# A change to a kernel

A Trainium2 kernel in raw Bass. Each change is traced through the code before it is run; then its result is given, and at the end why.

## The inputs

From the reference program:

~~~python
kernel_name = 'mk_dlrm_tower_d1_rec_r8_bd6c0c'
~~~

The reference program's inputs, by name, type and shape:

~~~text
dense_ctx: float32 [2048, 16]
ids: int32 [2048, 40]
tbl_0: float32 [1250, 32]
tbl_1: float32 [125000, 32]
tbl_2: float32 [125000, 32]
tbl_3: float32 [1000, 32]
tbl_4: float32 [1250, 32]
tbl_5: float32 [12500, 32]
tbl_6: float32 [12500, 32]
tbl_7: float32 [12500, 32]
tbl_8: float32 [1250, 32]
tbl_9: float32 [1250, 32]
tbl_10: float32 [12500, 32]
tbl_11: float32 [125000, 32]
tbl_12: float32 [1250, 32]
tbl_13: float32 [1000, 32]
tbl_14: float32 [1250, 32]
tbl_15: float32 [1250, 32]
tbl_16: float32 [125000, 32]
tbl_17: float32 [1000, 32]
tbl_18: float32 [1250, 32]
tbl_19: float32 [12500, 32]
tbl_20: float32 [12500, 32]
tbl_21: float32 [1000, 32]
tbl_22: float32 [12500, 32]
tbl_23: float32 [12500, 32]
tbl_24: float32 [1000, 32]
tbl_25: float32 [1250, 32]
tbl_26: float32 [1000, 32]
tbl_27: float32 [12500, 32]
tbl_28: float32 [12500, 32]
tbl_29: float32 [1250, 32]
tbl_30: float32 [12500, 32]
tbl_31: float32 [1000, 32]
tbl_32: float32 [125000, 32]
tbl_33: float32 [1250, 32]
tbl_34: float32 [1000, 32]
tbl_35: float32 [1000, 32]
tbl_36: float32 [1250, 32]
tbl_37: float32 [1250, 32]
tbl_38: float32 [1250, 32]
tbl_39: float32 [1000, 32]
W_top1: float32 [796, 512]
b_top1: float32 [512]
W_top2: float32 [512, 256]
b_top2: float32 [256]
W_top3: float32 [256, 1]
L0_rec_W: float32 [780, 32, 32]
~~~

## The kernel

This version passes the check below. Lines that stand in the diff are not repeated here, as marked.

~~~python
from contextlib import ExitStack
import numpy as np
import concourse.bass as bass
from concourse import mybir
B, F, D = 2048, 40, 32
P = 128
NB = 256
G = B // NB
T = NB // P
FC = P // D
C = F // FC
PARTS = 4
NCTX = 16
N1, N2 = 512, 256
M1, M2 = N1 // P, N2 // P
UNITS = [(ci, cj) for cj in range(C) for ci in range(cj + 1)]
NU = len(UNITS)
START = [c * (c + 1) // 2 for c in range(C + 1)]
UPB = 8
NZ = (NU + 1 + UPB - 1) // UPB
SLOTS = 5
SPLITS = 5
TILES = 2 * C + FC * (NU - C)
CU = TILES // FC
SU = CU // SPLITS
PIECES = M1 + M2 + 1
NS = 16
EXPONENT = 0x7F800000
TINY = 2.0 ** -60
X_EXP, S_EXP = 13, 12
F32, F16, BF16 = mybir.dt.float32, mybir.dt.float16, mybir.dt.bfloat16
# ... lines 32 to 43 stand in the diff
    return 2 * cj + q if ci == cj else 2 * C + FC * full + q
def split_of(u):
    return tile_of(u, 0) // (FC * SU)
def fields_of(u, q, s):
    ci, cj = UNITS[u]
    if ci == cj:
        return FC * cj + (s + 1 + q) % FC, FC * cj + s
    return FC * ci + q, FC * cj + s
def n_tiles(u):
    return 2 if UNITS[u][0] == UNITS[u][1] else FC
EARLY = sum(START[c] < LEAD_T for c in range(C))
def chunks_at(p, lead):
# ... lines 56 to 74 stand in the diff
            return stack.enter_context(nc.sbuf_tensor(name, shape, dt))
        def ps(name, shape, dt):
            return stack.enter_context(nc.psum_tensor(name, shape, dt))
        def sem(name):
            return stack.enter_context(nc.semaphore(name))
        s_parts = sb("s_parts", [P, TILES, P], F16)
        w_sum = sb("w_sum", [P, CU, P], F32)
        w_swapped = sb("w_swapped", [P, CU, P], F32)
        s_h = sb("s_h", [P, 2, SU, P], F16)
        s_l = sb("s_l", [P, 2, SU, P], F16)
        w_max = sb("w_max", [P, SPLITS + 1], F32)
        w_max_all = sb("w_max_all", [1, 3], F32)
        ones = sb("ones", [1, P], F32)
        s_power = sb("s_power", [P, 1], F32)
        s_scale = sb("s_scale", [P, 1], F32)
        undo_rows_s = sb("undo_rows_s", [NS, 2], F32)
        undo_scale = sb("undo_scale", [NS, 1], F32)
# ... lines 92 to 109 stand in the diff
        w3_s = sb("w3_s", [P, M2], F32)
        b1_s = sb("b1_s", [P, M1], F32)
        b2_s = sb("b2_s", [P, M2], F32)
        h1 = sb("h1", [P, M1, NB], F32)
        h2 = sb("h2", [P, M2, NB], F32)
        y_s = sb("y_s", [1, NB], F32)
        sel_s = sb("sel_s", [P, UPB, D], F32)
        selc_s = sb("selc_s", [P, FC, D], F32)
        eye_f = sb("eye_f", [P, P], F32)
        eye_h = sb("eye_h", [P, P], F16)
        eye_b = sb("eye_b", [P, P], BF16)
# ... lines 121 to 127 stand in the diff
        consts = sem("consts")
        mlp_weights = sem("mlp_weights")
        w_loaded = [sem(f"w_loaded{k}") for k in range(SPLITS)]
        wt_loaded = [sem(f"wt_loaded{k}") for k in range(SPLITS)]
        w_maxed, w_turned, w_power_known, s_power_out, s_scaled = (
            sem(n) for n in ("w_maxed", "w_turned", "w_power_known", "s_power_out", "s_scaled"))
        s_summed, s_high, s_low = (sem(n) for n in ("s_summed", "s_high", "s_low"))
        vector_step = sem("vector_step")
        s_placed = [sem(f"s_placed{k}") for k in range(SPLITS)]
        zeroed = sem("zeroed")
# ... lines 138 to 153 stand in the diff
        block = stack.enter_context(nc.Block())
        N_PLACED = 16 * PARTS * FC
        def gather_group(pool, g, first):
            for c in range(C):
                pool.wait_ge(ids_ready[c], g * 16 + 16)
                if not first:
                    pool.wait_ge(transposed, g * C + (c - C + 1))
                pool.sem_inc(chunk_begun, 1)
                for t in range(T):
                    for f in range(FC):
                        k = t * FC + f
                        pool.indirect_dma_start(
                            out=rows[:, c, t, f * D:(f + 1) * D], out_offset=None,
                            in_=tables[FC * c + f],
                            in_offset=bass.IndirectOffsetOnAxis(ap=idx[:, c, k:k + 1], axis=0),
                        ).then_inc(gathered[c], 16)
        N_GATHERED = 16 * T * FC
        @block.gpsimd
        def _(pool):
            gather_group(pool, 0, True)
            with pool.Fori(1, G) as g:
                gather_group(pool, g, False)
        @block.sync
        def _(sp):
            for c in range(C):
                sp.dma_start(idx[:, c, :], ids[:, 0, c, :]).then_inc(ids_ready[c], 16)
            def place(k):
                for q in range(FC):
                    for row, src in enumerate((s_h, s_h, s_l, s_l)):
                        tiles = s_parts[D * row:D * row + D, FC * SU * k:FC * SU * (k + 1), :]
                        sp.dma_start(tiles.rearrange("p (u q) n -> p u q n", q=FC)[:, :, q, :],
                                     src[D * q:D * q + D, k % 2, :, :]).then_inc(s_placed[k], 16)
            def reload_ids(g, c):
                sp.wait_ge(gathered[c], g * N_GATHERED + N_GATHERED)
                sp.dma_start(idx[:, c, :], ids[:, bass.ds(g + 1, 1), c, :].rearrange("p a k -> p (a k)")).then_inc(ids_ready[c], 16)
            for k in range(SPLITS):
                sp.dma_start(w_sum[:, k * SU:(k + 1) * SU, :],
                             w[:, k * SU:(k + 1) * SU, :]).then_inc(w_loaded[k], 16)
            sp.dma_start(eye_f[:, :], eyef).then_inc(consts, 16)
            sp.dma_start(sel_s[:, :, :], sel).then_inc(consts, 16)
            sp.dma_start(selc_s[:, :, :], selc).then_inc(consts, 16)
            sp.dma_start(sel_undo_f[:, :, :], sel_undo).then_inc(consts, 16)
            sp.dma_start(undo_rows_s[:, :], undo_rows).then_inc(consts, 16)
            for k in range(SPLITS):
                sp.dma_start(w_swapped[:, k * SU:(k + 1) * SU, :],
                             wt[:, k * SU:(k + 1) * SU, :]).then_inc(wt_loaded[k], 16)
            for k in range(SPLITS):
                if k == SPLITS - 1:
                    for c in range(C // 2):
                        reload_ids(0, c)
                sp.wait_ge(s_low, k + 1)
                place(k)
            sp.dma_start(w1_s[:, :, :], w1).then_inc(mlp_weights, 16)
            sp.dma_start(w2_s[:, :, :], w2).then_inc(mlp_weights, 16)
            sp.dma_start(w3_s[:, :], w3).then_inc(mlp_weights, 16)
            sp.dma_start(b1_s[:, :], b1).then_inc(mlp_weights, 16)
            sp.dma_start(b2_s[:, :], b2).then_inc(mlp_weights, 16)
            for c in range(C // 2, C):
                reload_ids(0, c)
            with sp.Fori(1, G - 1) as g:
                for c in range(C):
                    reload_ids(g, c)
        steps = [0]
        def in_turn(v, instruction):
            steps[0] += 1
            instruction.then_inc(vector_step, 1)
            v.wait_ge(vector_step, steps[0])
        def s_scale_step(v):
            for k in range(SPLITS):
                v.wait_ge(w_loaded[k], 16)
                in_turn(v, nc.vector.tensor_reduce(w_max[:, k:k + 1],
                                                   w_sum[:, k * SU:(k + 1) * SU, :].rearrange("p t n -> p (t n)"),
                                                   AX.X, ALU.max, apply_absolute_value=True))
# ... lines 227 to 238 stand in the diff
            in_turn(v, nc.vector.scalar_tensor_tensor(undo_scale[:, :], undo_rows_s[:, 0:1], s_power[0:NS, 0:1],
                                                      undo_rows_s[:, 1:2], ALU.mult, ALU.add))
            nc.vector.tensor_scalar(sel_undo_s[:, :, :], sel_undo_f[:, :, :], undo_scale[:, 0:1], None,
                                    ALU.mult).then_inc(undo_cast, 1)
        def split_s_vector(v, k):
            piece = slice(k * SU, (k + 1) * SU)
            v.wait_ge(wt_loaded[k], 16)
            nc.vector.tensor_tensor(w_sum[:, piece, :], w_sum[:, piece, :], w_swapped[:, piece, :],
                                    ALU.add).then_inc(s_summed, 1)
            v.wait_ge(s_high, k + 1)
            if k >= 2:
                v.wait_ge(s_placed[k - 2], N_PLACED)
            nc.vector.scalar_tensor_tensor(
# ... lines 252 to 290 stand in the diff
            nt = n_tiles(p)
# ... lines 292 to 340 stand in the diff
                a.wait_ge(s_scaled, 1)
            if k >= 2:
                a.wait_ge(s_placed[k - 2], N_PLACED)
            nc.scalar.activation(s_h[:, k % 2, :, :], w_sum[:, k * SU:(k + 1) * SU, :], ACT.Copy,
                                 scale=s_scale[:, 0:1]).then_inc(s_high, 1)
        def x_high_step(a, n, c, young):
            a.wait_ge(x_scaled, n + 1)
            if not (young and c < 2):
# ... lines 349 to 355 stand in the diff
            a.wait_ge(x_low, n + 1)
            pairs = parts[:, c % 2, :, :, :, :].rearrange("p t f a d -> p (t f) (a d)")
# ... lines 358 to 366 stand in the diff
                a.wait_ge(multiplied, g * NU + START[c - SLOTS + 1])
            elif not young:
                a.wait_ge(multiplied, g * NU - NU + START[c + C - SLOTS + 1])
            nc.scalar.activation(x_chunk[:, c % SLOTS, :], p_x[:, 0:NB], ACT.Copy).then_inc(bank_x_read, 1)
            if not young:
                a.wait_ge(y_ready, g * NU - NU + START[C - 1] + c + 1)
            nc.scalar.activation(x_stack[:, FC * c:FC * (c + 1), :], p_stack[:, :, :],
                                 ACT.Copy).then_inc(stack_ready, 1)
        def powers_out(a, g, k):
            a.wait_ge(turned, g * NZ + (k + 1))
# ... lines 377 to 438 stand in the diff
            if not (young and c == 0):
# ... lines 440 to 446 stand in the diff
                                               parts[:, c % 2, s, f, :, :].rearrange("p a d -> p (a d)"),
# ... lines 448 to 455 stand in the diff
                power = x_power[:, s, :].bitcast(BF16)[:, 1:2 * NS:2]
                last = nc.tensor.matmul(p_x[0:NS, s * P:(s + 1) * P], power, eye_b[:, :], start=True, stop=True)
            last.then_inc(turned, 1)
        def lay_out_undo(t, k, bank_uses):
            t.wait_ge(bank_x_read, bank_uses)
            nc.tensor.matmul(p_x[:, 0:NB], sel_undo_s[:, k, :], powers_t[:, :],
                             start=True, stop=True).then_inc(undo_made, 1)
        def interact(t, g, p, first):
            ci, cj = UNITS[p]
            if ci == 0:
                t.wait_ge(stack_ready, g * C + (cj + 1))
            if first and (p == 0 or split_of(p) > max(split_of(u) for u in range(p))):
# ... lines 468 to 567 stand in the diff
        for j in range(i + 1, F):
            pair_of[i, j] = pair_of[j, i] = len(pair_of) // 2
    tile_pairs = np.zeros((TILES, FC), np.int64)
    z_pair = np.full(NZ * P, -1, np.int64)
    seen = set()
    for u in range(NU):
        for q in range(n_tiles(u)):
            for s in range(FC):
                pair = pair_of[fields_of(u, q, s)]
                tile_pairs[tile_of(u, q), s] = pair
                if pair not in seen:
                    seen.add(pair)
                    z_pair[(u // UPB) * P + D * q + FC * (u % UPB) + s] = pair
    for r in range(NCTX):
        z_pair[(NU // UPB) * P + D * (r // FC) + FC * (NU % UPB) + r % FC] = F * (F - 1) // 2 + r
    sel = np.zeros((P, UPB, D), np.float32)
    for s in range(FC):
        for m in range(UPB):
            sel[D * s:D * s + D, m, FC * m + s] = 1
    selc = np.zeros((P, FC, D), np.float32)
    for r in range(NCTX):
        selc[r, r // FC, FC * (NU % UPB) + r % FC] = 1
    sel_undo = np.zeros((NS, NZ, P), np.float32)
    for u in range(NU):
        for q in range(FC):
            first = D * q + FC * (u % UPB)
            sel_undo[UNITS[u][0], u // UPB, first:first + FC] = 1
            sel_undo[C, NU // UPB, D * q + FC * (NU % UPB):D * q + FC * (NU % UPB) + FC] = 1
    undo_rows = np.zeros((NS, 2), np.float32)
    undo_rows[:C, 0] = 2.0 ** -(X_EXP + S_EXP)
    undo_rows[C:, 1] = 1
    return tile_pairs, z_pair, sel, selc, sel_undo, undo_rows
def kernel(**inputs):
    import concourse.bacc as bacc
    from concourse.bass_utils import run_bass_kernel_spmd
    tile_pairs, z_pair, sel, selc, sel_undo, undo_rows = _layouts()
    a = {k: np.asarray(v) for k, v in inputs.items()}
    ids = a["ids"].reshape(G, T, P, C, FC).transpose(2, 0, 3, 1, 4).reshape(P, G, C, T * FC)
    w = a["L0_rec_W"][tile_pairs]
    w = w.reshape(CU, FC, FC, D, D)
    w1 = np.zeros((NZ * P, N1), np.float32)
    w1[z_pair >= 0] = a["W_top1"][z_pair[z_pair >= 0]]
    arrays = {
        "ids_in": ids,
        "ctx_in": a["dense_ctx"].T,
        "w_in": w.transpose(1, 3, 0, 2, 4).reshape(P, CU, P),
        "wt_in": w.transpose(1, 4, 0, 2, 3).reshape(P, CU, P),
        "w1_in": w1.reshape(NZ, P, N1).transpose(1, 0, 2),
        "b1_in": a["b_top1"].reshape(M1, P).T,
        "w2_in": a["W_top2"].reshape(M1, P, N2).transpose(1, 0, 2),
        "b2_in": a["b_top2"].reshape(M2, P).T,
        "w3_in": a["W_top3"].reshape(M2, P).T,
        "sel_in": sel,
        "selc_in": selc,
        "sel_undo_in": sel_undo,
        "undo_rows_in": undo_rows,
        "eye_in": np.eye(P, dtype=np.float32),
    }
    tables = {f"table{f}_in": a[f"tbl_{f}"] for f in range(F)}
    arrays = {k: np.ascontiguousarray(v) for k, v in {**arrays, **tables}.items()}
    nc = bacc.Bacc("TRN2", target_bir_lowering=False, num_devices=1)
    aps = {k: nc.dram_tensor(k, v.shape, mybir.dt.from_np(v.dtype), kind="ExternalInput").ap()
           for k, v in arrays.items()}
    out = nc.dram_tensor("y_out", (1, B), F32, kind="ExternalOutput").ap()
    build(nc, aps["ids_in"], aps["ctx_in"], aps["w_in"], aps["wt_in"], aps["w1_in"], aps["b1_in"],
          aps["w2_in"], aps["b2_in"], aps["w3_in"], aps["sel_in"], aps["selc_in"], aps["sel_undo_in"],
          aps["undo_rows_in"], aps["eye_in"],
          [aps[f"table{f}_in"] for f in range(F)], out)
    r = run_bass_kernel_spmd(nc, [arrays], core_ids=[0])
    return r.results[0]["y_out"].reshape(B, 1)
~~~

## The check

Each version is built for the chip and then run in the instruction-level simulator with its race detector on. The run must end, and the outputs must be finite and agree with the reference within bounds. A version can fail by a data race, a semaphore race, a deadlock, NaN or inf, wrong values, a read of memory that it has not written, or a refusal by the build. The simulator fills memory that was never written with NaN and refuses most reads of bytes that still belong to an earlier tile. The race detector takes semaphore waits and drains, with what follows from them, as order. Queue order serves between TensorE's matmuls and transposes, except in the row-tile case below; on another engine it does not order a compute instruction's write after an earlier compute instruction's read, whatever the distance. It also counts as data races, when nothing orders them, two engines on one PSUM bank and 32-partition quadrant, reads included; two matmuls from different row tiles of one tiling mode into one bank and quadrant; and two Pool instructions in which different Q7 cores both read or both write the same 16 partitions, the cores being counted from each operand's start partition. A wait on an engine's compute instruction covers its earlier compute instructions. Most reads of SBUF or PSUM bytes last written under another tensor's name are refused, padding included.

## Change 1, to the kernel above

~~~diff
--- before.py
+++ after.py
@@ -32,12 +32,23 @@
 I32, U32 = mybir.dt.int32, mybir.dt.uint32
 AX = mybir.AxisListType
 ALU, ACT = mybir.AluOpType, mybir.ActivationFunctionType
-LEAD_S, LEAD_L, LEAD_D, LEAD_T = 6, 4, 3, 3
+LEAD_M, LEAD_S, LEAD_L, LEAD_T = 7, 6, 4, 3
+TURN_AT = {UPB * k + 7: k for k in range(NZ - 1)} | {50: NZ - 1}
+UNDO_AT = {UPB * k + 8: k for k in range(NZ - 1)} | {51: NZ - 1}
+Z_OUT_AT = {UPB * k + 10: k for k in range(NZ - 1)}
+LATE = 2
 CTX_AT = 4
-PIECE_AT = {1: 0, 2: 1, 4: 2, 5: 3, 9: 4, 10: 5, 11: 6}
-TURN_AT = {UPB * k + 6: k for k in range(NZ - 1)} | {49: NZ - 1}
-UNDO_AT = {UPB * k + 8 - (k > 0): k for k in range(NZ - 1)} | {50: NZ - 1}
+DENSE_FROM = {3: (3, 2, 2), 6: (3, 2, 2), 9: (3, 2, 2), 12: (3, 2, 2),
+              16: (1,) * 4, 20: (1,) * 4, 25: (1,) * 2}
+HEAD_AT = 22
+Y_READ_AT = 30
 SPLIT_AT = {-6: 0, -5: 1, 1: 2, 7: 3, 18: 4}
+DENSE_AT = {}
+for _i, (_at, _counts) in enumerate(DENSE_FROM.items()):
+    for _n, _count in enumerate(_counts):
+        DENSE_AT[_at + _n] = [(_i, sum(_counts[:_n]) + _m) for _m in range(_count)]
+def dense_ks(i):
+    return NZ if i < M1 else M1 if i < M1 + M2 else M2
 def tile_of(u, q):
     ci, cj = UNITS[u]
     full = u - cj
@@ -56,19 +67,19 @@
     own = [(c, False) for c in range(C) if START[c] - lead == p]
     nxt = [(c, True) for c in range(C) if START[c] - lead + NU == p]
     return own + nxt
-def bank_x_steps(p, first=False, last=False):
+def bank_x_steps(p, last=False):
     steps = [("chunk", c, nxt) for c, nxt in chunks_at(p, LEAD_T) if not (nxt and last)]
     steps += [("turn", TURN_AT[p], False)] if p in TURN_AT else []
     steps += [("undo", UNDO_AT[p], False)] if p in UNDO_AT else []
-    steps += [("dense", PIECE_AT[p], False)] if p in PIECE_AT and not first else []
     return steps
 USES = sum(len(bank_x_steps(p)) for p in range(NU))
-Y_USES = sum(len(bank_x_steps(p)) for p in range(max(PIECE_AT) + 1))
 def bank_x_uses(g):
-    return g * USES + (EARLY - PIECES)
-def undo_use(k, first, last):
-    steps = [step for p in range(NU) for step in bank_x_steps(p, first, last)]
+    return g * USES + EARLY
+def undo_use(k, last):
+    steps = [step for p in range(NU) for step in bank_x_steps(p, last)]
     return steps.index(("undo", k, False)) + 1
+def y_tiles(p):
+    return slice(FC - n_tiles(p), FC) if p == 0 else slice(0, n_tiles(p))
 def build(nc, ids, ctx, w, wt, w1, b1, w2, b2, w3, sel, selc, sel_undo, undo_rows, eyef, tables, out):
     with ExitStack() as stack:
         def sb(name, shape, dt):
@@ -92,18 +103,18 @@
         sel_undo_f = sb("sel_undo_f", [NS, NZ, P], F32)
         sel_undo_s = sb("sel_undo_s", [NS, NZ, P], BF16)
         x_max = sb("x_max", [P, 2, T], F32)
-        x_clamped = sb("x_clamped", [P, 2, T], F32)
         x_power = sb("x_power", [P, T, NS], F32)
         x_scale = sb("x_scale", [P, 2, T], F32)
         powers_t = sb("powers_t", [NS, NB], BF16)
         undo = sb("undo", [P, 2, NB], F32)
         idx = sb("idx", [P, C, T * FC], I32)
-        rows = sb("rows", [P, C, T, P], F32)
+        rows = sb("rows", [P, C, T, P + 1], F32)
         parts = sb("parts", [P, 2, T, FC, PARTS, D], F16)
         x_stack = sb("x_stack", [P, F, NB], F16)
         x_chunk = sb("x_chunk", [P, SLOTS, NB], F32)
-        prod = sb("prod", [P, 2, FC, NB], F32)
+        prod = sb("prod", [P, 3, FC, NB], F32)
         z = sb("z", [P, NZ, NB], F32)
+        z_head = sb("z_head", [P, NB], F32)
         ctx_t = sb("ctx_t", [P, NB], F32)
         w1_s = sb("w1_s", [P, NZ, N1], F32)
         w2_s = sb("w2_s", [P, M1, N2], F32)
@@ -121,7 +132,8 @@
         p_y = ps("p_y", [P, 2, FC, NB], F32)
         p_stack = ps("p_stack", [P, FC, NB], F16)
         p_x = ps("p_x", [P, 512], F32)
-        p_z = ps("p_z", [P, 2, 512], F32)
+        p_d = ps("p_d", [P, 512], F32)
+        p_z = ps("p_z", [P, 512], F32)
         ids_ready = [sem(f"ids_ready{c}") for c in range(C)]
         gathered = [sem(f"gathered{c}") for c in range(C)]
         chunk_begun = sem("chunk_begun")
@@ -138,16 +150,18 @@
         eye_cast = sem("eye_cast")
         x_maxed, x_scaled, x_high, x_low, x_repeated = (
             sem(n) for n in ("x_maxed", "x_scaled", "x_high", "x_low", "x_repeated"))
-        x_clamp, x_powered = sem("x_clamp"), sem("x_powered")
+        x_powered = sem("x_powered")
         turned, undo_made, undo_cast = (sem(n) for n in ("turned", "undo_made", "undo_cast"))
         transposed = sem("transposed")
         stack_ready = sem("stack_ready")
         bank_x_read = sem("bank_x_read")
+        piece_read = sem("piece_read")
         y_ready = sem("y_ready")
         multiplied = sem("multiplied")
         reduced = sem("reduced")
         ctx_added = sem("ctx_added")
         z_copied = sem("z_copied")
+        head_moved = sem("head_moved")
         ctx_loaded = sem("ctx_loaded")
         piece_done = sem("piece_done")
         y_stored = sem("y_stored")
@@ -227,12 +241,12 @@
             nc.vector.tensor_reduce(w_max[:, SPLITS:SPLITS + 1], w_max[:, 0:SPLITS], AX.X,
                                     ALU.max).then_inc(w_maxed, 1)
             v.wait_ge(w_turned, 1)
-            in_turn(v, nc.vector.tensor_reduce(w_max_all[:, 0:1], p_z[0:1, 1, 0:P], AX.X, ALU.max))
+            in_turn(v, nc.vector.tensor_reduce(w_max_all[:, 0:1], p_d[0:1, 0:P], AX.X, ALU.max))
             in_turn(v, nc.vector.tensor_scalar(w_max_all[:, 1:2], w_max_all[:, 0:1], TINY, None, ALU.max))
             nc.vector.tensor_scalar(w_max_all[:, 2:3].bitcast(I32), w_max_all[:, 1:2].bitcast(I32),
                                     EXPONENT, None, ALU.bitwise_and).then_inc(w_power_known, 1)
             v.wait_ge(s_power_out, 1)
-            in_turn(v, nc.vector.tensor_copy(s_power[:, :], p_z[:, 1, 256:257]))
+            in_turn(v, nc.vector.tensor_copy(s_power[:, :], p_d[:, 256:257]))
             nc.vector.tensor_scalar(s_scale[:, :].bitcast(I32), s_power[:, :].bitcast(I32), -1.0,
                                     float((254 + S_EXP) << 23), ALU.mult, ALU.add).then_inc(s_scaled, 1)
             v.wait_ge(consts, 16 * 5)
@@ -252,39 +266,42 @@
                 s_l[:, k % 2, :, :].rearrange("p t n -> p (t n)"),
                 w_sum[:, piece, :].rearrange("p t n -> p (t n)"), s_scale[:, 0:1],
                 s_h[:, k % 2, :, :].rearrange("p t n -> p (t n)"), ALU.mult, ALU.subtract).then_inc(s_low, 1)
-        def x_scale_step(v, g, n, c, young, turns):
+        def x_max_step(v, g, n, c, young):
             v.wait_ge(gathered[c], g * N_GATHERED + N_GATHERED)
             if not (young and c < 2):
-                v.wait_ge(x_low, n - 1)
+                v.wait_ge(x_powered, n - 1)
             nc.vector.tensor_reduce(x_max[:, c % 2, :], rows[:, c, :, :], AX.X, ALU.max,
                                     apply_absolute_value=True).then_inc(x_maxed, 1)
+        def x_power_step(v, n, c, turns):
             v.wait_ge(x_maxed, n + 1)
-            nc.vector.tensor_scalar(x_clamped[:, c % 2, :], x_max[:, c % 2, :], TINY, None,
-                                    ALU.max).then_inc(x_clamp, 1)
-            v.wait_ge(x_clamp, n + 1)
             if turns is not None:
                 v.wait_ge(turned, turns)
-            nc.vector.tensor_scalar(x_power[:, :, c].bitcast(I32), x_clamped[:, c % 2, :].bitcast(I32),
+            nc.vector.tensor_scalar(x_power[:, :, c].bitcast(I32), x_max[:, c % 2, :].bitcast(I32),
                                     EXPONENT, None, ALU.bitwise_and).then_inc(x_powered, 1)
+        def x_scale_step(v, n, c, young):
             v.wait_ge(x_powered, n + 1)
+            if not (young and c < 2):
+                v.wait_ge(x_low, n - 1)
             nc.vector.tensor_scalar(x_scale[:, c % 2, :].bitcast(I32), x_power[:, :, c].bitcast(I32), -1.0,
                                     float((254 + X_EXP) << 23), ALU.mult, ALU.add).then_inc(x_scaled, 1)
         def x_low_step(v, n, c):
             v.wait_ge(x_high, n + 1)
             for t in range(T):
                 last = nc.vector.scalar_tensor_tensor(
-                    parts[:, c % 2, t, :, 1, :], rows[:, c, t, :].rearrange("p (f d) -> p f d", f=FC),
+                    parts[:, c % 2, t, :, 1, :], rows[:, c, t, 0:P].rearrange("p (f d) -> p f d", f=FC),
                     x_scale[:, c % 2, t:t + 1], parts[:, c % 2, t, :, 0, :], ALU.mult, ALU.subtract)
             last.then_inc(x_low, 1)
-        def z_out(v, g, k, first, last):
-            v.wait_ge(bank_x_read, (EARLY if first else bank_x_uses(g)) + undo_use(k, first, last))
+        def z_out(v, g, k, young, last):
+            v.wait_ge(bank_x_read, bank_x_uses(g) + undo_use(k, last))
             if k < NZ - 1:
                 v.wait_ge(reduced, g * NU + UPB * (k + 1))
             else:
                 v.wait_ge(ctx_added, g + 1)
-            if k == 0 and not first:
+            if k == 0 and not young:
+                v.wait_ge(head_moved, g)
+            if k == 1 and not young:
                 v.wait_ge(piece_done, g * PIECES - PIECES + M1)
-            nc.vector.tensor_tensor(z[:, k, :], p_z[:, k % 2, 0:NB], undo[:, k % 2, :],
+            nc.vector.tensor_tensor(z[:, k, :] if k else z_head[:, :], p_z[:, 0:NB], undo[:, k % 2, :],
                                     ALU.mult).then_inc(z_copied, 1)
         def product(v, g, p, first):
             ci, cj = UNITS[p]
@@ -292,49 +309,51 @@
             if ci == 0:
                 v.wait_ge(stack_ready, g * C + (cj + 1))
             v.wait_ge(y_ready, g * NU + (p + 1))
-            if p >= 2:
-                v.wait_ge(reduced, g * NU + (p - 1))
-            elif p == 0 and not first:
-                v.wait_ge(reduced, g * NU)
+            if p >= 3:
+                v.wait_ge(reduced, g * NU + (p - 2))
+            elif not first:
+                v.wait_ge(reduced, g * NU + (p - 3))
             nc.vector.tensor_tensor(
-                prod[:, p % 2, 0:nt, :], p_y[:, p % 2, 0:nt, :],
+                prod[:, p % 3, y_tiles(p), :], p_y[:, p % 2, y_tiles(p), :],
                 x_chunk[:, cj % SLOTS, :].unsqueeze(1).broadcast_to([P, nt, NB]),
                 ALU.mult).then_inc(multiplied, 1)
-        def turns_before(g, p):
-            k = sum(at < p for at in TURN_AT)
-            return g * NZ + k if k or not isinstance(g, int) or g else None
-        def vector_prepare(v, g, p, first, last):
-            for c, nxt in chunks_at(p, LEAD_L):
-                if not (nxt and last):
-                    x_low_step(v, (g + 1) * C + c if nxt else g * C + c, c)
-            for c, nxt in chunks_at(p, LEAD_S):
-                if not (nxt and last):
-                    gg = g + 1 if nxt else g
-                    x_scale_step(v, gg, gg * C + c, c, first and not nxt, turns_before(g, p))
-        def vector_group(v, g, first=False, last=False):
-            for p in range(NU):
-                if first and p in SPLIT_AT:
-                    split_s_vector(v, SPLIT_AT[p])
-                vector_prepare(v, g, p, first, last)
+        def vector_position(v, g, p, first=False, last=False):
+            def chunks(lead):
+                return [(c, g + 1 if nxt else g, (g + 1 if nxt else g) * C + c, first and not nxt)
+                        for c, nxt in chunks_at(p, lead) if not (nxt and last)]
+            if first and p in SPLIT_AT:
+                split_s_vector(v, SPLIT_AT[p])
+            for c, _gg, n, _young in chunks(LEAD_L):
+                x_low_step(v, n, c)
+            for c, _gg, n, young in chunks(LEAD_S):
+                x_scale_step(v, n, c, young)
+            for c, gg, n, young in chunks(LEAD_M):
+                x_max_step(v, gg, n, c, young)
+            if p in Z_OUT_AT:
+                z_out(v, g, Z_OUT_AT[p], first, last)
+            if p == LATE and not first:
+                z_out(v, g - 1, NZ - 1, False, False)
+            if p >= 0:
                 product(v, g, p, first)
-                if p % UPB == 1 and p > UPB:
-                    z_out(v, g, p // UPB - 1, first, last)
-            z_out(v, g, NZ - 1, first, last)
+            for c, _gg, n, _young in chunks(LEAD_M):
+                k = sum(at < p for at in TURN_AT)
+                x_power_step(v, n, c, g * NZ + k if k or not first else None)
         @block.vector
         def _(v):
             nc.vector.memset(ctx_t[:, :], 0.0).then_inc(zeroed, 1)
             nc.vector.memset(x_power[:, :, :], 1.0).then_inc(zeroed, 1)
             nc.vector.memset(ones[:, :], 1.0).then_inc(zeroed, 1)
-            v.wait_ge(zeroed, 3)
+            nc.vector.memset(rows[:, :, :, P:P + 1], TINY).then_inc(zeroed, 1)
+            v.wait_ge(zeroed, 4)
             s_scale_step(v)
-            for p in range(-LEAD_S, 0):
-                if p in SPLIT_AT:
-                    split_s_vector(v, SPLIT_AT[p])
-                vector_prepare(v, 0, p, True, False)
-            vector_group(v, 0, first=True)
+            for p in range(-LEAD_M, NU):
+                vector_position(v, 0, p, first=True)
             with v.Fori(1, G - 1) as g:
-                vector_group(v, g)
-            vector_group(v, G - 1, last=True)
+                for p in range(NU):
+                    vector_position(v, g, p)
+            for p in range(NU):
+                vector_position(v, G - 1, p, last=True)
+            z_out(v, G - 1, NZ - 1, False, True)
         def split_s_scalar(a, k):
             a.wait_ge(s_summed, k + 1)
             if k == 0:
@@ -349,7 +368,7 @@
                 a.wait_ge(transposed, n - 1)
             for t in range(T):
                 last = nc.scalar.activation(parts[:, c % 2, t, :, 0, :],
-                                            rows[:, c, t, :].rearrange("p (f d) -> p f d", f=FC),
+                                            rows[:, c, t, 0:P].rearrange("p (f d) -> p f d", f=FC),
                                             ACT.Copy, scale=x_scale[:, c % 2, t:t + 1])
             last.then_inc(x_high, 1)
         def repeat_parts(a, n, c):
@@ -358,9 +377,6 @@
             nc.scalar.activation(pairs[:, :, 2 * D:4 * D], pairs[:, :, 0:2 * D], ACT.Copy).then_inc(x_repeated, 1)
         def load_ctx(a, g):
             a.dma_start(ctx_t[0:NCTX, :], ctx[:, bass.ds(g * NB, NB)]).then_inc(ctx_loaded, 16)
-        def store_y(a, g, uses):
-            a.wait_ge(bank_x_read, uses)
-            a.dma_start(out[:, bass.ds(g * NB, NB)], y_s[:, :]).then_inc(y_stored, 16)
         def transposed_out(a, g, n, c, young):
             a.wait_ge(transposed, n + 1)
             if c >= SLOTS:
@@ -377,62 +393,70 @@
             nc.scalar.activation(powers_t[:, :], p_x[0:NS, 0:NB], ACT.Copy).then_inc(bank_x_read, 1)
         def undo_out(a, g, k, first):
             a.wait_ge(undo_made, g * NZ + (k + 1))
-            if not (first and k < 2):
+            if k >= 2:
                 a.wait_ge(z_copied, g * NZ + (k - 1))
+            elif not first:
+                a.wait_ge(z_copied, g * NZ)
             nc.scalar.activation(undo[:, k % 2, :], p_x[:, 0:NB], ACT.Copy).then_inc(bank_x_read, 1)
         def piece_out(a, g, i, young):
             a.wait_ge(piece_done, g * PIECES + (i + 1))
             if i < M1:
-                nc.scalar.activation(h1[:, i, :], p_x[:, 0:NB], ACT.Relu,
-                                     bias=b1_s[:, i:i + 1]).then_inc(bank_x_read, 1)
+                nc.scalar.activation(h1[:, i, :], p_d[:, 0:NB], ACT.Relu,
+                                     bias=b1_s[:, i:i + 1]).then_inc(piece_read, 1)
             elif i < M1 + M2:
                 m = i - M1
-                nc.scalar.activation(h2[:, m, :], p_x[:, 0:NB], ACT.Relu,
-                                     bias=b2_s[:, m:m + 1]).then_inc(bank_x_read, 1)
+                nc.scalar.activation(h2[:, m, :], p_d[:, 0:NB], ACT.Relu,
+                                     bias=b2_s[:, m:m + 1]).then_inc(piece_read, 1)
             else:
                 if not young:
                     a.wait_ge(y_stored, g * 16)
-                nc.scalar.activation(y_s[:, :], p_x[0:1, 0:NB], ACT.Copy).then_inc(bank_x_read, 1)
-        def scalar_group(a, g, first=False, last=False, positions=range(NU)):
-            for p in positions:
-                for c, nxt in chunks_at(p, LEAD_D):
-                    if not (nxt and last):
-                        repeat_parts(a, (g + 1) * C + c if nxt else g * C + c, c)
-                if first and p in SPLIT_AT:
-                    split_s_scalar(a, SPLIT_AT[p])
-                for kind, i, nxt in bank_x_steps(p, first, last):
-                    if kind == "chunk":
-                        gg = g + 1 if nxt else g
-                        transposed_out(a, gg, gg * C + i, i, first and not nxt)
-                    elif kind == "turn":
-                        powers_out(a, g, i)
-                    elif kind == "undo":
-                        undo_out(a, g, i, first)
-                    else:
+                nc.scalar.activation(y_s[:, :], p_d[0:1, 0:NB], ACT.Copy).then_inc(piece_read, 1)
+                a.wait_ge(piece_read, g * PIECES + PIECES)
+                a.dma_start(out[:, bass.ds(g * NB, NB)], y_s[:, :]).then_inc(y_stored, 16)
+        def scalar_position(a, g, p, first=False, last=False):
+            if first and p in SPLIT_AT:
+                split_s_scalar(a, SPLIT_AT[p])
+            for kind, i, nxt in bank_x_steps(p, last):
+                gg = g + 1 if nxt else g
+                if kind == "chunk":
+                    repeat_parts(a, gg * C + i, i)
+                    transposed_out(a, gg, gg * C + i, i, first and not nxt)
+                elif kind == "turn":
+                    powers_out(a, g, i)
+                elif kind == "undo":
+                    undo_out(a, g, i, first)
+            if p == HEAD_AT:
+                a.wait_ge(z_copied, g * NZ + 1)
+                if not first:
+                    a.wait_ge(piece_done, g * PIECES - PIECES + M1)
+                nc.scalar.activation(z[:, 0, :], z_head[:, :], ACT.Copy).then_inc(head_moved, 1)
+            if not first:
+                for i, k in DENSE_AT.get(p, []):
+                    if k == dense_ks(i) - 1:
                         piece_out(a, g - 1, i, False)
-                    if (kind, i) == ("dense", PIECES - 1):
-                        store_y(a, g - 1, bank_x_uses(g) + Y_USES)
-                if p == CTX_AT and not first:
+                if p == CTX_AT:
                     a.wait_ge(ctx_added, g)
                     load_ctx(a, g)
-                for c, nxt in chunks_at(p, LEAD_S):
-                    if not (nxt and last):
-                        x_high_step(a, (g + 1) * C + c if nxt else g * C + c, c, first and not nxt)
+            for c, nxt in chunks_at(p, LEAD_S):
+                if not (nxt and last):
+                    x_high_step(a, (g + 1) * C + c if nxt else g * C + c, c, first and not nxt)
         @block.scalar
         def _(a):
+            a.wait_ge(zeroed, 4)
+            load_ctx(a, 0)
             a.wait_ge(consts, 16 * 5)
             nc.scalar.activation(eye_b[:, :], eye_f[:, :], ACT.Copy).then_inc(eye_cast, 1)
             nc.scalar.activation(eye_h[:, :], eye_f[:, :], ACT.Copy).then_inc(eye_cast, 1)
-            a.wait_ge(zeroed, 1)
-            load_ctx(a, 0)
-            scalar_group(a, 0, first=True, positions=range(-LEAD_S, NU))
+            for p in range(-LEAD_S, NU):
+                scalar_position(a, 0, p, first=True)
             a.wait_ge(mlp_weights, 16 * 5)
             with a.Fori(1, G - 1) as g:
-                scalar_group(a, g)
-            scalar_group(a, G - 1, last=True)
+                for p in range(NU):
+                    scalar_position(a, g, p)
+            for p in range(NU):
+                scalar_position(a, G - 1, p, last=True)
             for i in range(PIECES):
                 piece_out(a, G - 1, i, False)
-            store_y(a, G - 1, G * USES)
             a.wait_ge(y_stored, 16 * G)
         def transpose_chunk(t, n, c, bank_uses, young):
             t.wait_ge(x_repeated, n + 1)
@@ -440,7 +464,7 @@
                 t.wait_ge(stack_ready, n)
                 t.wait_ge(bank_x_read, bank_uses)
             for s in range(T):
-                nc.tensor.transpose(p_x[:, s * P:(s + 1) * P], rows[:, c, s, :], eye_f[:, :])
+                nc.tensor.transpose(p_x[:, s * P:(s + 1) * P], rows[:, c, s, 0:P], eye_f[:, :])
             for s in range(T):
                 for f in range(FC):
                     last = nc.tensor.transpose(p_stack[:, f, s * P:(s + 1) * P],
@@ -448,8 +472,8 @@
                                                eye_h[:, :])
             last.then_inc(transposed, 1)
         def turn_powers(t, g, p, bank_uses, last_group):
-            done = sum(START[c] - LEAD_S <= p for c in range(C))
-            early = 0 if last_group else sum(START[c] - LEAD_S + NU <= p for c in range(C))
+            done = sum(START[c] - LEAD_M < p for c in range(C))
+            early = 0 if last_group else sum(START[c] - LEAD_M + NU < p for c in range(C))
             t.wait_ge(x_powered, g * C + (done + early))
             t.wait_ge(bank_x_read, bank_uses)
             for s in range(T):
@@ -468,100 +492,105 @@
                 t.wait_ge(s_placed[split_of(p)], N_PLACED)
             if p >= 2:
                 t.wait_ge(multiplied, g * NU + (p - 1))
-            elif p == 0 and not first:
-                t.wait_ge(multiplied, g * NU)
+            elif not first:
+                t.wait_ge(multiplied, g * NU + (p - 2))
             for q in range(n_tiles(p)):
-                tile = tile_of(p, q)
+                tile, y = tile_of(p, q), y_tiles(p).start + q
                 if ci != cj:
                     x_i = x_stack[:, FC * ci + q, :]
-                    last = nc.tensor.matmul(p_y[:, p % 2, q, :], s_parts[:, tile, :], x_i,
+                    last = nc.tensor.matmul(p_y[:, p % 2, y, :], s_parts[:, tile, :], x_i,
                                             start=True, stop=True)
                 else:
                     for s in range(FC):
                         x_i = x_stack[:, fields_of(p, q, s)[0], :]
-                        last = nc.tensor.matmul(p_y[D * s:D * s + D, p % 2, q, :],
+                        last = nc.tensor.matmul(p_y[D * s:D * s + D, p % 2, y, :],
                                                 s_parts[:, tile, D * s:D * s + D], x_i, start=True, stop=True)
             last.then_inc(y_ready, 1)
         def reduce(t, g, p, first):
             k, m = p // UPB, p % UPB
-            if m == 0 and k >= 2:
-                t.wait_ge(z_copied, g * NZ + (k - 1))
-            elif p == 0 and not first:
-                t.wait_ge(z_copied, g * NZ)
+            if m == 0 and not (k == 0 and first):
+                t.wait_ge(z_copied, g * NZ + k)
             t.wait_ge(multiplied, g * NU + (p + 1))
             for q in range(n_tiles(p)):
                 begin = not any(n_tiles(u) > q for u in range(UPB * k, p))
                 end = k < NZ - 1 and not any(n_tiles(u) > q for u in range(p + 1, UPB * (k + 1)))
-                last = nc.tensor.matmul(p_z[D * q:D * q + D, k % 2, 0:NB], sel_s[:, m, :],
-                                        prod[:, p % 2, q, :], start=begin, stop=end)
+                last = nc.tensor.matmul(p_z[D * q:D * q + D, 0:NB], sel_s[:, m, :],
+                                        prod[:, p % 3, y_tiles(p).start + q, :], start=begin, stop=end)
             last.then_inc(reduced, 1)
         def add_ctx(t, g):
             t.wait_ge(ctx_loaded, g * 16 + 16)
             for q in range(FC):
-                last = nc.tensor.matmul(p_z[D * q:D * q + D, (NZ - 1) % 2, 0:NB], selc_s[:, q, :], ctx_t[:, :],
+                last = nc.tensor.matmul(p_z[D * q:D * q + D, 0:NB], selc_s[:, q, :], ctx_t[:, :],
                                         start=False, stop=True)
             last.then_inc(ctx_added, 1)
-        def dense_piece(t, g, i, bank_uses):
-            if i == 0:
+        def dense_product(t, g, i, k):
+            if (i, k) == (0, 0):
                 t.wait_ge(z_copied, g * NZ + NZ)
-            t.wait_ge(bank_x_read, bank_uses)
+                t.wait_ge(head_moved, g + 1)
+            elif k == 0:
+                t.wait_ge(piece_read, g * PIECES + i)
+            begin, end = k == 0, k == dense_ks(i) - 1
             if i < M1:
-                for k in range(NZ):
-                    last = nc.tensor.matmul(p_x[:, 0:NB], w1_s[:, k, i * P:(i + 1) * P], z[:, k, :],
-                                            start=k == 0, stop=k == NZ - 1)
+                last = nc.tensor.matmul(p_d[:, 0:NB], w1_s[:, k, i * P:(i + 1) * P], z[:, k, :],
+                                        start=begin, stop=end)
             elif i < M1 + M2:
                 m = i - M1
-                for k in range(M1):
-                    last = nc.tensor.matmul(p_x[:, 0:NB], w2_s[:, k, m * P:(m + 1) * P], h1[:, k, :],
-                                            start=k == 0, stop=k == M1 - 1)
+                last = nc.tensor.matmul(p_d[:, 0:NB], w2_s[:, k, m * P:(m + 1) * P], h1[:, k, :],
+                                        start=begin, stop=end)
             else:
-                for k in range(M2):
-                    last = nc.tensor.matmul(p_x[0:1, 0:NB], w3_s[:, k:k + 1], h2[:, k, :],
-                                            start=k == 0, stop=k == M2 - 1)
-            last.then_inc(piece_done, 1)
+                last = nc.tensor.matmul(p_d[0:1, 0:NB], w3_s[:, k:k + 1], h2[:, k, :], start=begin, stop=end)
+            if end:
+                last.then_inc(piece_done, 1)
         def tensor_group(t, g, first=False, last=False):
-            uses = EARLY if first else bank_x_uses(g)
+            uses = bank_x_uses(g)
             for p in range(NU):
-                for kind, i, nxt in bank_x_steps(p, first, last):
+                interact(t, g, p, first)
+                for kind, i, nxt in bank_x_steps(p, last):
                     if kind == "chunk":
                         transpose_chunk(t, (g + 1) * C + i if nxt else g * C + i, i, uses, False)
                     elif kind == "turn":
                         turn_powers(t, g, p, uses, last)
                     elif kind == "undo":
                         lay_out_undo(t, i, uses)
-                    else:
-                        dense_piece(t, g - 1, i, uses)
                     uses = uses + 1
-                if p >= 2:
-                    reduce(t, g, p - 2, first)
-                interact(t, g, p, first)
-            reduce(t, g, NU - 2, first)
-            reduce(t, g, NU - 1, first)
-            add_ctx(t, g)
-            return uses
+                if not first:
+                    for i, k in DENSE_AT.get(p, []):
+                        dense_product(t, g - 1, i, k)
+                    if p == Y_READ_AT:
+                        t.wait_ge(piece_read, g * PIECES)
+                if p >= LATE:
+                    reduce(t, g, p - LATE, first)
+                elif not first:
+                    reduce(t, g - 1, p - LATE + NU, False)
+                    if p == LATE - 1:
+                        add_ctx(t, g - 1)
         @block.tensor
         def _(t):
             t.wait_ge(consts, 16 * 5)
             t.wait_ge(w_maxed, 1)
-            nc.tensor.matmul(p_z[0:1, 1, 0:P], w_max[:, SPLITS:SPLITS + 1], eye_f[:, :],
+            nc.tensor.matmul(p_d[0:1, 0:P], w_max[:, SPLITS:SPLITS + 1], eye_f[:, :],
                              start=True, stop=True).then_inc(w_turned, 1)
             t.wait_ge(w_power_known, 1)
-            nc.tensor.matmul(p_z[:, 1, 256:257], ones[:, :], w_max_all[:, 2:3],
+            nc.tensor.matmul(p_d[:, 256:257], ones[:, :], w_max_all[:, 2:3],
                              start=True, stop=True).then_inc(s_power_out, 1)
             t.wait_ge(eye_cast, 2)
             t.wait_ge(undo_cast, 1)
             uses = 0
             for p in range(-LEAD_S, 0):
-                for _kind, c, _nxt in bank_x_steps(p, first=True):
+                for _kind, c, _nxt in bank_x_steps(p):
                     transpose_chunk(t, c, c, uses, True)
                     uses += 1
             tensor_group(t, 0, first=True)
             t.wait_ge(mlp_weights, 16 * 5)
             with t.Fori(1, G - 1) as g:
                 tensor_group(t, g)
-            uses = tensor_group(t, G - 1, last=True)
+            tensor_group(t, G - 1, last=True)
+            for u in range(NU - LATE, NU):
+                reduce(t, G - 1, u, False)
+            add_ctx(t, G - 1)
             for i in range(PIECES):
-                dense_piece(t, G - 1, i, uses + i)
+                for k in range(dense_ks(i)):
+                    dense_product(t, G - 1, i, k)
 def _layouts():
     pair_of = {}
     for i in range(F):
~~~

### Trace

1. Hunks in order.
- Constants: `LEAD_M`=7, new `TURN_AT`, `UNDO_AT`, `Z_OUT_AT`, `LATE`=2, `DENSE_AT`, `HEAD_AT`, `Y_READ_AT`.
- `bank_x_steps` loses dense steps; `bank_x_uses` = g·USES+EARLY; new `y_tiles`.
- SBUF: `rows` widened to P+1, `prod` three slots, new `z_head`, `x_clamped` gone.
- PSUM: `p_z` one bank, new `p_d`. Semaphores `piece_read`, `head_moved`.
- Setup moves to `p_d`.
- Vector: max/power/scale steps split; `z_out`, `product` waits; `vector_position`; memset of the pad column.
- Scalar: `0:P` slices, `undo_out`, `piece_out` on `p_d`, head copy.
- Tensor: `turn_powers`, `interact`, late `reduce`, `dense_product`.

2. Numbers. C=10, NU=55, NZ=7, PIECES=7, START=0,1,3,6,10,15,21,28,36,45,55. EARLY=2 (START<3). Turns at 7,15,23,31,39,47,50; undos at 8,16,24,32,40,48,51; z_out at 10,18,26,34,42,50, and k=6 at p=2 of the next group. Chunk steps (lead 3) at 0,3,7,12,18,25,33,42, next-group 52,53. USES=24.

3. Space. PSUM banks: `p_y` 8 KiB=4, `p_stack` 1, `p_x` 1, `p_d` 1, `p_z` 1: eight, as before. SBUF before, per partition: `s_parts` 200·256=51200, `w_sum`+`w_swapped` 51200, `s_h`+`s_l` 10240, `sel_undo` 3584+1792, `powers_t` 512, `undo` 2048, `idx` 320, `rows` 10240, `parts` 4096, `x_stack` 20480, `x_chunk` 5120, `prod` 8192, `z` 7168, `ctx_t` 1024, `w1_s` 14336, `w2_s` 4096, `h1`/`h2`/`y_s` 7168, `sel_s`+`selc_s` 1536, eyes 1024, `ones` 512, `x_power` 128, small tensors about 100: about 206,116. Growth: `rows` 80, `prod` 4096, `z_head` 1024, minus 16: about 211,300. The Trainium skill ("SBUF — State Buffer") gives about 208 KiB = 212,992 usable. Roughly 1,700 bytes remain for alignment over about 45 tensors: tight but inside.

4. `rows` pad. The reduce reads 129 columns; column 128 is written by `memset(rows[:, :, :, P:P + 1], TINY)` and `v.wait_ge(zeroed, 4)` precedes the first reduce. Gathers write columns 0:128 only, disjoint bytes. The max thus equals the old clamp.

5. Vector scale chain. `x_max[c%2]` is overwritten after `x_powered >= n-1`, i.e. chunk n-2's power read. With lead 7: c0 at -7, c1 -6, c2 -4; power follows in the same position, scale one later with `x_powered >= n+1`. `x_scale` slot reuse waits `x_low >= n-1`: chunk 2 scale at -3, chunk 0 low at -4; steady state c0' low at 51, c2' scale at 52. `x_low` implies `x_high`, so the scalar read is covered too.

6. Is `x_power[:, :, c]` rewritten under a turn? Power at p waits `turned >= g·7+k`, turns before p; the turn at p waits powers at positions <p. A power and a turn at the same p would be unordered. Power positions: 3,8,14,21,29,38, next 48,49,51,54; none is a turn position. Values: turn 47 still sees own columns 0..9, needed up to unit 47 (ci ≤ 8). Turn 50 serves units 48–54, ci=3..9; columns 0,1 are already next-group, column 2 changes at 51 after `turned >= g·7+7`. Correct.

7. Single `p_z` bank. `reduce` at m=0 waits `z_copied >= g·7+k`. Unit 8 is reduced at p=10; `z_out(0)` at vector p=10 waits `reduced >= g·55+8`, unit 7 at tensor p=9, needing product 7. No cycle: `interact(10)` needs only product 8. Across groups: tensor p=0,1 reduce units 53,54 and `add_ctx(g-1)`; `z_out(g-1,6)` waits `ctx_added >= g`; `reduce(g,0)` waits `z_copied >= 7g`. `undo_use(6,False)`: undo at 51 precedes 52,53, so `last` makes no difference.

8. `y_tiles(0)` = 2:4. Slot 0 of `p_y`: tiles 0–1 one bank, 2–3 the next. Unit 54 is diagonal (tiles 0:2, slot 0). `interact(g,0)` waits `multiplied >= 55g-2`: units 0..52 done. It writes the second bank of slot 0, last read by product 52 (four tiles): covered; product 54 reads the first bank only. `interact(g,1)` waits 55g-1, covering 53 in slot 1. `interact(g,2)` waits 55g+1, covering 54 and 0. Ordered.

9. `prod` slots. Product 0 (slot 0, 2:4) waits `reduced >= 55g-3`, units to 51, the last user of those tiles; 54 uses 0:2. Product 1 waits 55g-2 (unit 52, slot 1); product 2 waits 55g-1 (unit 53, slot 2, reduced at tensor p=0); product 3 waits 55g+1, covering 54 and 0. All reachable.

10. `undo` slots. k=0 waits `z_copied >= 7g`, covering `z_out(g-1,6)` on slot 0. k=1 waits the same value; slot 1's reader `z_out(g-1,5)` is count 7g-1. k=6 at 51 waits 7g+5, given at 42.

11. `z`, `z_head`. Dense pieces 0–3 run at tensor 3–14. `z_out(1)` at 18 waits `piece_done >= 7g-3`; `z_out(g-1,6)` writing `z[6]` follows such a wait of group g-1. The head copy at 22 waits `z_copied >= 7g+1` and the same `piece_done`. `z_out(0)` waits `head_moved >= g`. `dense_product(0,0)` waits 7g'+7 and `head_moved >= g'+1`. Closed.

12. `p_d`. Pieces i≥1 wait `piece_read >= 7g'+i`. Piece (0,0) has no such wait: the previous y read is covered by `t.wait_ge(piece_read, g * PIECES)` at p=30 of the preceding group, which also serves the tail (49). For group 0's first piece, the setup reads of `p_d` precede `undo_cast`. The second setup matmul waits `w_power_known`, which follows the `in_turn` reduce. `piece_out` positions 5,8,11,14,19,23,26 match the last k. `h1` rewriting follows `piece_done` of later matmuls; `y_s` waits `y_stored`; the store waits `piece_read >= 7g+7`. No other group opens in this bank.

13. Scalar versus tensor cycles. At a chunk step scalar runs `repeat_parts` then waits `transposed`; tensor first runs `interact(p)`, needing `stack_ready` for cj only at START[cj], three positions after its chunk step. `transposed_out` waits: chunk 5 at 12 needs `multiplied >= START[1]`; chunk 9 at 42 needs 15; c0' at 52 needs 21; c2 at p=0 waits `y_ready >= 55(g-1)+48`, c0' 55g+46. All earlier. `x_high` at scalar p needs scale at vector p, which precedes product p; `z_out(5)` at vector 50 needs the undo read at scalar 48. In group 0, `x_max(c0)` at -7 needs only gathers; `split_s_vector(0)` at -6 meets scalar's split at -6. `z_out(1)` and the head copy wait `piece_done >= 7g-3`; both are skipped when first.

14. Context. `load_ctx(0)` follows `zeroed >= 4`, all four memsets. `load_ctx(g)` at scalar 4 waits `ctx_added >= g`, given at tensor p=1. `add_ctx(g-1)` waits `ctx_loaded >= 16g`; the next load is issued only after that add, so one DMA is in flight. Quadrants 2,3 of k=6 open with `begin` at unit 48, four tiles.

15. Gather overwrite of `rows` waits `transposed`, which follows `x_repeated`, `x_low`, scale, power and `x_maxed` of that chunk. Lines 349–355 and 377–438 are partly left out; the diff shows their waits.

16. Weighing. No unordered access, cycle or wrong index was found. The riskiest new access is `interact(g,0)` writing `p_y` slot 0 while product 54 may still read; `y_tiles` moving it to the other bank and `multiplied >= g*NU-2` close it. The SBUF margin is the remaining risk. A pass is expected.

Verdict before the run: it passes the check (chance of passing: 77 in 100).

### Result

The version passed the check.

## Why change 1 passed

A near version failed with a data race:

~~~text
PsumBankConflict: PSUM bank conflict (core 0): DVE READ(p_z) and the earlier PE WRITE(p_z) both use PSUM bank 7, partitions 0-31, and nothing orders them: the earlier instruction is PE instruction #204 and engine DVE is only synchronized with PE instructions through #203.
Prior Instruction I-2912 :  PE Matmult wait:S[multiplied]>=15 out=[dt.float32@p_z_set+256:[[512, 32], [1, 256]]] in=[dt.float32@prod_set+2048:[[3072, 128], [1, 256]], dt.float32@sel_s_set+192:[[256, 128], [1, 32]]] start_tensor_calc=False stop_tensor_calc=False tile_size=(128, 32) tile_position=(0, 0) 
[cut]
~~~

From that version to this one (the hunks that bear on the fault; 9 others are left out):

~~~diff
--- before.py
+++ after.py
@@ -36,13 +36,16 @@
 TURN_AT = {UPB * k + 7: k for k in range(NZ - 1)} | {50: NZ - 1}
 UNDO_AT = {UPB * k + 8: k for k in range(NZ - 1)} | {51: NZ - 1}
-Z_OUT_AT = {17: 0} | {UPB * k + 11: k for k in range(1, NZ - 1)}
+Z_OUT_AT = {UPB * k + 10: k for k in range(NZ - 1)}
 LATE = 2
 CTX_AT = 4
-LAYER_AT = (3, 19, 25)
+DENSE_FROM = {3: (3, 2, 2), 6: (3, 2, 2), 9: (3, 2, 2), 12: (3, 2, 2),
+              16: (1,) * 4, 20: (1,) * 4, 25: (1,) * 2}
+HEAD_AT = 22
+Y_READ_AT = 30
 SPLIT_AT = {-6: 0, -5: 1, 1: 2, 7: 3, 18: 4}
 DENSE_AT = {}
-for _at, _pieces, _ks in zip(LAYER_AT, (range(M1), range(M1, M1 + M2), [M1 + M2]), (NZ, M1, M2)):
-    for _n, _product in enumerate((i, k) for i in _pieces for k in range(_ks)):
-        DENSE_AT.setdefault(_at + _n // 2, []).append(_product)
+for _i, (_at, _counts) in enumerate(DENSE_FROM.items()):
+    for _n, _count in enumerate(_counts):
+        DENSE_AT[_at + _n] = [(_i, sum(_counts[:_n]) + _m) for _m in range(_count)]
 def dense_ks(i):
     return NZ if i < M1 else M1 if i < M1 + M2 else M2
@@ -129,6 +133,6 @@
         p_stack = ps("p_stack", [P, FC, NB], F16)
         p_x = ps("p_x", [P, 512], F32)
-        p_d = ps("p_d", [P, 2, NB], F32)
-        p_z = ps("p_z", [P, 2, NB], F32)
+        p_d = ps("p_d", [P, 512], F32)
+        p_z = ps("p_z", [P, 512], F32)
         ids_ready = [sem(f"ids_ready{c}") for c in range(C)]
         gathered = [sem(f"gathered{c}") for c in range(C)]
@@ -294,6 +299,8 @@
                 v.wait_ge(ctx_added, g + 1)
             if k == 0 and not young:
+                v.wait_ge(head_moved, g)
+            if k == 1 and not young:
                 v.wait_ge(piece_done, g * PIECES - PIECES + M1)
-            nc.vector.tensor_tensor(z[:, k, :], p_z[:, k % 2, :], undo[:, k % 2, :],
+            nc.vector.tensor_tensor(z[:, k, :] if k else z_head[:, :], p_z[:, 0:NB], undo[:, k % 2, :],
                                     ALU.mult).then_inc(z_copied, 1)
         def product(v, g, p, first):
@@ -497,13 +509,11 @@
         def reduce(t, g, p, first):
             k, m = p // UPB, p % UPB
-            if m == 0 and k >= 2:
-                t.wait_ge(z_copied, g * NZ + (k - 1))
-            elif p == 0 and not first:
-                t.wait_ge(z_copied, g * NZ)
+            if m == 0 and not (k == 0 and first):
+                t.wait_ge(z_copied, g * NZ + k)
             t.wait_ge(multiplied, g * NU + (p + 1))
             for q in range(n_tiles(p)):
                 begin = not any(n_tiles(u) > q for u in range(UPB * k, p))
                 end = k < NZ - 1 and not any(n_tiles(u) > q for u in range(p + 1, UPB * (k + 1)))
-                last = nc.tensor.matmul(p_z[D * q:D * q + D, k % 2, :], sel_s[:, m, :],
+                last = nc.tensor.matmul(p_z[D * q:D * q + D, 0:NB], sel_s[:, m, :],
                                         prod[:, p % 3, y_tiles(p).start + q, :], start=begin, stop=end)
             last.then_inc(reduced, 1)
~~~

The tightest place is `p_z`, cut from two banks to one. The deciding rule is in the message and in the Trainium skill ("PSUM — Partial Sum Buffer"): two engines on one bank and quadrant collide even at different addresses.

The near version declared `p_z` as `[P, 2, NB]`: two 1 KiB halves in one 2 KiB bank. It kept the wait `if m == 0 and k >= 2`, so the reduces of units 8–15 had no `z_copied` wait. I-2912 is the reduce of unit 14: `multiplied>=15`, `sel_s_set+192` is m=6, `prod_set+2048` is slot 2, `p_z_set+256` is half 1. The message is cut before the DVE read, but it can be placed: `z_out` for k=1 to 5 waits for `reduced` 16 or more and for k=6 for `ctx_added`, and each covers unit 14. That leaves `z_out` for k=0, placed at 17 by `{17: 0}`, reading half 0, whose `reduced` wait of 8 covers only units 0–7. In the kernel before the change the same wait was safe because `[P, 2, 512]` gave each half its own bank.

The passing version uses `if m == 0 and not (k == 0 and first): t.wait_ge(z_copied, g * NZ + k)`. Unit 8's reduce now waits for `z_out` of k=0, which waits `reduced >= g * NU + 8`, so the engines alternate. `Z_OUT_AT` moves that read to 10, where unit 8 is reduced; left at 17 it would deadlock (not run). `z_head` receives the early result while dense pieces still read `z[:, 0, :]`.

On a chip. No chip run of this version is shown, and a pass in the simulator leaves that open.

The trace in hindsight. Step 7 decided it: it took the single `p_z` bank, quoted the `z_copied` wait at m=0 and the `reduced` wait in `z_out`, and found no cycle at position 10. One clause of step 7 is false as written: `interact(10)` needs more than product 8, since unit 10 has `ci == 0` and also waits for `stack_ready` of chunk 4; that comes from the chunk step at 7, so there is still no cycle. Step 16 ranked the `p_y` write at p=0 as the riskiest access; the near version's failure points to `p_z`. The pass settles step 3's doubt about SBUF space (about 211,300 of about 212,800 bytes); that step rested on an estimate for small tensors and alignment. Step 15 noted left-out lines, but the waits it used are printed.

To carry over. When a change shrinks or repacks a double-buffered PSUM tensor, compute which 2 KiB bank each slot lands in. If slots share a bank, check that every matmul into it is ordered against the other engine's read of any slot, not only of the same slot.
